# A change to a kernel

A Trainium2 kernel in raw Bass for eight cores. Each change is traced through the code before it is run; then its result is given, and at the end why.

## The inputs

From the reference program:

~~~python
kernel_name = 'mk_hybrid_d1_jaxref_r8_827d92'
~~~

The reference program's inputs, by name, type and shape, before any split over the cores:

~~~text
L0_attn_a_x: float32 [2, 1024, 128]
L0_attn_a_Wq: float32 [128, 128]
L0_attn_a_bq: float32 [128]
L0_attn_a_Wkd: float32 [128, 64]
L0_attn_a_bkd: float32 [64]
L0_attn_a_Wku: float32 [32, 256]
L0_attn_a_bku: float32 [256]
L0_attn_a_Wo: float32 [128, 128]
L0_attn_a_bo: float32 [128]
L0_attn_b_W_q: float32 [128, 128]
L0_attn_b_W_k: float32 [128, 128]
L0_attn_b_W_v: float32 [128, 128]
L0_attn_b_W_o: float32 [128, 128]
L0_attn_b_W_down_kv: float32 [128, 32]
L0_attn_b_W_up_k: float32 [32, 128]
L0_attn_b_W_up_v: float32 [32, 128]
L0_ffn_gate_w: float32 [64, 128]
L0_ffn_gate_bias: float32 [64]
L0_ffn_eg_w: float32 [64, 64, 128]
L0_ffn_eu_w: float32 [64, 64, 128]
L0_ffn_ed_w: float32 [64, 128, 64]
L0_ffn_sg_w: float32 [128, 128]
L0_ffn_su_w: float32 [128, 128]
L0_ffn_sd_w: float32 [128, 128]
~~~

## The kernel

This version passes the check below. Parts that the changes do not touch are left out, as marked.

~~~python
from contextlib import ExitStack
import concourse.bass as bass
from concourse import mybir
F32 = mybir.dt.float32
BF16 = mybir.dt.bfloat16
F16 = mybir.dt.float16
ALU = mybir.AluOpType
ACT = mybir.ActivationFunctionType
AX = mybir.AxisListType
U32 = mybir.dt.uint32
P = 128
B, T, C, H = 2, 1024, 128, 16
D = C // H
CORES = 8
KT = T // P
OWN = B * KT // CORES
PAIRS_OF_TILES = KT // OWN
HG = 4
NG = H // HG
BANK = 512
E, I, TOPK, GROUPS, TOPG = 64, 64, 6, 8, 4
PAIRS = E // 2
LAT = 32
EPS = 1e-5
XS, WS, HS = 16.0, 256.0, 16.0
QS = 16.0
TERMS = 3
LS = 4.0
LROWS = TERMS * LAT
DECAY = 0.01
BELOW = -1e30
# ... lines 32 to 35 left out
PICKED = PAIRS
WU2 = STACKS2 * P + C
KPOS2 = KT + OWN
class Phase:
    def __init__(self, nc, whole, scope, label, like=None):
        self.nc, self.whole, self.scope, self.label = nc, whole, scope, label
        self.sems, self.like = {}, like.sems if like else {}
    def sem(self, *names):
        for n in names:
            if n not in self.sems:
                self.sems[n] = self.like[n] if n in self.like else \
                    self.whole.enter_context(self.nc.semaphore(f"{n}_{self.label}"))
        made = [self.sems[n] for n in names]
        return made if len(made) > 1 else made[0]
    def sb(self, name, shape, dt):
        return self.scope.enter_context(self.nc.sbuf_tensor(f"{name}_{self.label}", shape, dt))
def clear_semaphores(sp, phases):
    numbers = sorted({s.num for ph in phases for s in ph.sems.values()})
    first = numbers[0]
    for n, after in zip(numbers, numbers[1:] + [None]):
        if after != n + 1:
            sp.sem_clear(range(first, n + 1))
            first = after
def kernel_program(nc, ins, spread, out):
    with ExitStack() as whole:
        def keep(s, shape, dt):
            return whole.enter_context(nc.sbuf_tensor(s, shape, dt))
        ps = whole.enter_context(nc.psum_tensor("ps", [P, 8 * BANK], F32))
        def bank(i, n=1):
            return ps[:, i * BANK:(i + n) * BANK]
        phases = {}
        def phase(label, scope, like=None):
            phases[label] = Phase(nc, whole, scope, label, phases.get(like))
            return phases[label]
# ... lines 70 to 91 left out
        ident_loaded, first_loaded, later_loaded, second_loaded = (
            whole.enter_context(nc.semaphore(s)) for s in ("ident_loaded", "first_loaded", "later_loaded", "second_loaded"))
        attn_first = keep("attn_tok", [P, KT, NG, HG, D], F32)
        with ExitStack() as layer:
            def lb(s, shape, dt):
                return layer.enter_context(nc.sbuf_tensor(s, shape, dt))
            q_stack = lb("q_stack", [P, NG, HG, T], F16)
            k_stack = lb("k_stack", [P, NG, T], F16)
            with ExitStack() as scope:
                x_first = scope.enter_context(nc.sbuf_tensor("x_first", [P, KT, C], F32))
                xnT = scope.enter_context(nc.sbuf_tensor("xnT_1", [P, T], F32))
                q_flat = scope.enter_context(nc.sbuf_tensor("q_flat", [P, NG, T], F16))
# ... lines 104 to 115 left out
        with ExitStack() as layer:
            xh, xl = (layer.enter_context(nc.sbuf_tensor(s, [P, T], F16)) for s in ("xh", "xl"))
            score = layer.enter_context(nc.sbuf_tensor("score", [P, KT, E], F32))
            with ExitStack() as scope:
                xnT = scope.enter_context(nc.sbuf_tensor("xnT_2", [P, T], F32))
# ... lines 121 to 126 left out
        with ExitStack() as layer:
            def lb(s, shape, dt):
                return layer.enter_context(nc.sbuf_tensor(s, shape, dt))
# ... lines 130 to 133 left out
            with ExitStack() as scope:
                xnT = attn_first[:, :, :, :, :].rearrange("p t g h d -> p (t g h d)")
                q_flat = scope.enter_context(nc.sbuf_tensor("q_flat2", [P, STACKS2, OWN * P], F16))
# ... lines 137 to 144 left out
            with ExitStack() as scope:
                xnT = scope.enter_context(nc.sbuf_tensor("xnT_4", [P, OWN * P], F32))
# ... lines 147 to 150 left out
LOGITS = 6
def norm_phase(nc, ph, x, tiles, w, xnT, bank, halves=None, attention=None, start=None):
# ... lines 153 to 170 left out
    def some(k):
        return range(per * k, per * (k + 1))
    def part(k):
        return slice(per * k, per * (k + 1))
    def chunk(k):
        return slice(k * width, (k + 1) * width)
    def columns(t):
        return slice(t % per * P, (t % per + 1) * P)
    with nc.Block() as block:
# ... lines 180 to 182 left out
            def _(sp):
                x_tiles = x_in.rearrange("(t p) c -> p t c", p=P)
                for k in range(chunks):
                    sp.dma_start(x[:, part(k), :], x_tiles[:, part(k), :]).then_inc(x_loaded[k], 16)
                for n, (dst, src) in enumerate(first):
                    sp.dma_start(dst.ap(), src).then_inc(first_loaded if n else ident_loaded, 16)
                for dst, src in later:
                    sp.dma_start(dst.ap(), src).then_inc(later_loaded, 16)
                sp.dma_start(x_tok[:, :, :], x_own_order.rearrange("(t p) c -> p t c", p=P)).then_inc(later_loaded, 16)
        @block.vector
        def _(dve):
            def statistics(k):
                if attention:
                    dve.wait_ge(out_ps, k + 1)
                    rows = x[:, part(k), :].rearrange("p t c -> p (t c)")
                    nc.vector.tensor_tensor(rows, rows, bank(2 + k % 2)[:, 0:width], ALU.add).then_inc(added, 1)
                    dve.wait_ge(added, k + 1)
                elif start:
# ... lines 201 to 208 left out
            def normalise(k):
                dve.wait_ge(rstd_ready, k + 1)
                nc.vector.scalar_tensor_tensor(out=ve[:, 3, part(k)], in0=mv[:, part(k), 0], scalar=-1.0,
                                               in1=ve[:, 2, part(k)], op0=ALU.mult, op1=ALU.mult)\
                    .then_inc(shift_ready, 1)
                if k in by_dve:
                    dve.wait_ge(shift_ready, k + 1)
                    for t in some(k):
                        nc.vector.tensor_scalar(xn[:, t, :], x[:, t, :], ve[:, 2, t:t + 1], ve[:, 3, t:t + 1],
                                                ALU.mult, ALU.add).then_inc(xn_ready[k], 1)
            def low_half(k):
                dve.wait_ge(high_ready, k + 1)
                nc.vector.scalar_tensor_tensor(out=halves[1][:, chunk(k)], in0=bank(4 + k)[:, 0:width], scalar=XS,
                                               in1=halves[0][:, chunk(k)], op0=ALU.mult, op1=ALU.subtract)
# ... lines 223 to 232 left out
            def clear_some(n0, n1):
                for n in range(n0, n1):
                    g, h = divmod(2 * n, HG)
                    clear(nc, q_stack[:, g:g + 1, h:h + 2, :])
# ... lines 237 to 248 left out
        def _(pe):
            if attention:
                attn_tok, wo = attention
                def turn(k):
                    for t in some(k):
                        last = nc.tensor.transpose(bank(k % 2)[:, columns(t)],
                                                   attn_tok[:, t].rearrange("p g h d -> p (g h d)"), ident[:, :])
                    last.then_inc(attn_turned, 1)
# ... lines 257 to 266 left out
            def logits(k):
                pe.wait_ge(xnT_ready, k + 1)
                for t in some(k):
                    last = nc.tensor.matmul(bank(LOGITS + k)[:, t % per * E:(t % per + 1) * E], xnT[:, t * P:(t + 1) * P],
                                            w["gate"][:, :], start=True, stop=True)
                last.then_inc(logits_ps, 1)
            for t in range(tiles):
                pe.wait_ge(xn_ready[t // per], t % per + 1)
                nc.tensor.transpose(bank(4 + t // per)[:, columns(t)], xn[:, t, :], ident[:, :]).then_inc(turned, 1)
                if halves and t % per == per - 1 and t >= per:
                    logits(t // per - 1)
# ... lines 278 to 285 left out
            def normalise(k):
                act.wait_ge(shift_ready, k + 1)
                for t in some(k):
                    nc.scalar.activation(xn[:, t, :], x[:, t, :], ACT.Identity, scale=ve[:, 2, t:t + 1],
                                         bias=ve[:, 3, t:t + 1]).then_inc(xn_ready[k], 1)
# ... lines 291 to 305 left out
def clear(nc, stack):
    return nc.gpsimd.memset(stack[:, :, :, :].rearrange("p s h t -> p (s h t)").bitcast(U32), 0)
def project_first(nc, ph, w, xnT, v_group, q_flat, q_stack, k_stack, bank, first):
# ... lines 309 to 318 left out
    RING = 4
# ... lines 320 to 324 left out
    jobs = [(o, g, k) for o in range(2) for g in range(NG) for k in range(chunks)]
    factors, stacks = w["factors"], (q_flat, k_stack)
    def chunk(k):
        return slice(k * BANK, (k + 1) * BANK)
    with nc.Block() as block:
        @block.sync
        def _(sp):
            for g in range(NG):
                sp.wait_ge(stacked, (g + 1) * chunks)
                for h in range(HG):
                    rows = slice(PITCH1 * h, PITCH1 * (h + 1))
                    sp.dma_start(q_stack[rows, g, h, :], q_flat[rows, g, :]).then_inc(placed, 16)
            sp.wait_ge(placed, 16 * NG * HG)
        @block.tensor
# ... lines 339 to 417 left out
def project_second(nc, ph, w, xnT, v_group, q_flat, q_stack, keys, bank):
# ... lines 419 to 429 left out
    VALUES = 4
    value = ph.sb("q_value", [P, VALUES, own], F32)
    q_taken = ph.sb("q_high_of_low_rows", [P, VALUES, own], F16)
    RING, TAKEN = 6, 3
# ... lines 434 to 438 left out
    AGAIN = chunks
    side_ready, side_taken, side_split = ([ph.sem(f"{n}{c}") for c in range(len(pieces))]
                                          for n in ("side_ready", "side_taken", "side_split"))
    jobs = keys.jobs(0)
    factors = w["factors"]
    QB = 2
    def chunk(k):
        return slice(k * BANK, (k + 1) * BANK)
    piece = keys.piece
    def low(of, c):
        return factors[0:of, c:c + 1]
    def key_bank(j):
        return bank(QB + (j + VALUES) % RING)[:, 0:pieces[jobs[j][1]][1]]
    with nc.Block() as block:
        @block.sync
        def _(sp):
            sp.wait_ge(cleared, 1)
            sp.wait_ge(q_stacked, STACKS2)
            for h in range(PER2):
                rows = slice(PITCH2 * h, PITCH2 * (h + 1))
                sp.dma_start(q_stack[rows, :, h, :], q_flat[rows, :, :]).then_inc(placed, 16)
            sp.wait_ge(placed, 16 * PER2)
        @block.tensor
        def _(pe):
            def query(s):
                if s >= VALUES:
                    pe.wait_ge(value_ready, s - VALUES + 1)
                nc.tensor.matmul(bank(QB + s % VALUES)[:, 0:own], w["b_wq"][:, s, :], xnT[:, 0:own], start=True,
                                 stop=True).then_inc(q_ps, 1)
            for k in range(chunks):
                nc.tensor.matmul(bank(k), w["b_wk"][:, :], xnT[:, chunk(k)], start=True, stop=False)
                nc.tensor.matmul(bank(k), w["b_wv"][:, :], xnT[:, chunk(k)], start=False, stop=True).then_inc(kv_ps, 1)
                query(2 * k)
                query(2 * k + 1)
# ... lines 473 to 477 left out
            pe.wait_ge(weight_split, 1)
            for j, (s, c) in enumerate(jobs):
                pe.wait_ge(side_split[c], 1)
                if j == 2:
# ... lines 482 to 490 left out
        def _(act):
            nc.scalar.activation(wu_high[:, :, :], w["b_wu"][:, :, :], ACT.Copy, scale=low(LROWS, MLATW))\
                .then_inc(weight_high, 1)
            def query(s):
                act.wait_ge(value_ready, s + 1)
                if s >= VALUES:
                    act.wait_ge(q_stacked, s - VALUES + 1)
                nc.scalar.activation(q_taken[:, s % VALUES, :], value[:, s % VALUES, :], ACT.Copy, scale=low(P, MQ2))\
                    .then_inc(q_taken_ready, 1)
            def side(c):
                act.wait_ge(side_ready[c], 1)
                nc.scalar.activation(side_high[:, :, piece(c)], sides[:, :, piece(c)], ACT.Copy, scale=low(LROWS, MSIDE))\
                    .then_inc(side_taken[c], 1)
# ... lines 504 to 517 left out
            for s in range(2 * chunks, STACKS2):
                query(s)
            for j, (s, c) in enumerate(jobs):
                act.wait_ge(k_ps, j + 1)
                if j >= TAKEN:
# ... lines 523 to 525 left out
        def _(dve):
# ... lines 527 to 529 left out
            def query(s):
                dve.wait_ge(q_ps, s + 1)
                if s >= VALUES:
                    dve.wait_ge(q_stacked, s - VALUES + 1)
                nc.vector.tensor_tensor(value[:, s % VALUES, :], bank(QB + s % VALUES)[:, 0:own], w["q_decay"][:, :],
                                        ALU.mult).then_inc(value_ready, 1)
            def decay(c):
                n = pieces[c][1]
                latents = raw[:, 0:own] if c == AGAIN else raw[:, piece(c)]
                dve.wait_ge(raw_ready, 1 if c == AGAIN else c + 1)
                nc.vector.tensor_tensor(sides[:, :, piece(c)],
                                        latents.rearrange("p (o n) -> p o n", o=1).broadcast_to([LROWS, 2, n]),
                                        w["k_decay"][:, :, piece(c)], ALU.mult).then_inc(side_ready[c], 1)
            def split(c):
                dve.wait_ge(side_taken[c], 1)
                nc.vector.tensor_tensor(sides3[:, :, piece(c)], sides[:, :, piece(c)], side_high[:, :, piece(c)],
                                        ALU.subtract).then_inc(side_split[c], 1)
# ... lines 547 to 560 left out
            for s in range(2 * chunks + 2, STACKS2):
                query(s)
            for j, (s, c) in enumerate(jobs):
                dve.wait_ge(k_taken_ready, j + 1)
                nc.vector.tensor_tensor(k_stack[:, s, piece(c)], key_bank(j), taken[:, j % TAKEN, 0:pieces[c][1]],
# ... lines 566 to 572 left out
        def _(pool):
            def query(s):
                pool.wait_ge(q_taken_ready, s + 1)
                nc.gpsimd.tensor_tensor(q_flat[:, s, :], value[:, s % VALUES, :], q_taken[:, s % VALUES, :],
                                        ALU.subtract).then_inc(q_stacked, 1)
            clear(nc, q_stack).then_inc(cleared, 1)
            for s in range(2 * chunks):
                query(s)
            pool.wait_ge(plain_taken, 1)
            nc.gpsimd.tensor_tensor(plain3[:, :], raw[:, :], plain_high[:, :], ALU.subtract).then_inc(plain_split, 1)
            for s in range(2 * chunks, STACKS2):
                query(s)
class DecayedKeys:
    TAKEN = 3
    def __init__(self, nc, w, wu, sides3, k_stack):
        self.nc, self.w, self.wu, self.sides3, self.k_stack = nc, w, wu, sides3, k_stack
        self.pieces = [(k * BANK, BANK) for k in range(T // BANK)] + [(T, OWN * P)]
    def jobs(self, g):
        stacks = HG // PER2
        return [(g * stacks + s, c) for c in range(len(self.pieces)) for s in range(stacks)]
    def piece(self, c):
        return slice(self.pieces[c][0], self.pieces[c][0] + self.pieces[c][1])
    def product(self, dst, s, c):
        for side in range(2):
            last = self.nc.tensor.matmul(dst, self.wu[:, side, s * P:(s + 1) * P], self.sides3[:, side, self.piece(c)],
                                         start=side == 0, stop=side == 1)
        return last
    def take(self, dst, src):
        return self.nc.scalar.activation(dst, src, ACT.Identity, scale=self.w["factors"][:, MK2:MK2 + 1],
                                         bias=self.w["factors"][:, CK2:CK2 + 1])
HOP, TRANSFER = 0.2, 4.2
def mixed_order(todo, steps, s_banks, st_banks, probs, first_units):
    free, exps, values, whole = [], [], [], []
    maxima, rows, sums = {}, {}, {}
    keys_done = pe = dve = act = pool = 0.0
    turn = turned_back = n = i = given = 0
    blocks = 1 + max(step[0] for step in steps)
    order = []
    while True:
        def bank_free():
            at = len(free)
            if at < first_units:
                return free[at - s_banks - st_banks] if at >= s_banks + st_banks else 0.0
            return max(free[first_units - 1], free[at - s_banks])
        choices = []
        if turn in maxima:
            choices.append((max(pe, bank_free() + HOP, maxima[turn] + HOP), -1.0, ("MT", turn, 0, 0)))
        if given < len(todo):
            item, (_, _, costs, needs) = todo[given][0], todo[given]
            start = max(pe, bank_free() + HOP, keys_done + HOP if needs else 0.0)
            choices.append((start, dve - start, item))
        if n < len(steps) and n - probs < len(values) and steps[n][0] in rows:
            start = max(pe, exps[-st_banks] + HOP if len(exps) >= st_banks else 0.0, rows[steps[n][0]])
            choices.append((start, act - start, ("ST", n, i, 0)))
        v = len(values)
        if v < n:
            b = steps[v][0]
            start = max(pe, whole[v] + HOP, sums[b - 2] + HOP if b - 2 in sums else 0.0)
            choices.append((start, (probs - (n - v)) * sum(a for _, a in steps[v][1]), ("PV", v, 0, 0)))
        if turned_back in sums:
            choices.append((max(pe, bank_free() + HOP, sums[turned_back] + HOP), 0.4, ("ON", turned_back, 0, 0)))
        if not choices:
            return order
        first = min(start for start, _, _ in choices)
        start, _, item = min((c for c in choices if c[0] <= first + 0.1), key=lambda c: c[1])
        order.append(item)
        kind, a = item[0], item[1]
        if kind in ("S", "K"):
            _, last, (on_pe, on_act, on_dve), _ = todo[given]
            given += 1
            pe = start + on_pe
            if kind == "K":
                act = max(act, pe + HOP) + on_act
                dve = keys_done = max(dve, act + HOP) + on_dve
            else:
                dve = max(dve, pe + HOP) + on_dve
            free.append(dve)
            if last:
                dve += 0.3
                maxima[a] = dve
        elif kind == "MT":
            pe = start + 0.11
            dve = max(dve, pe + HOP) + 0.28
            free.append(dve)
            rows[a] = dve + TRANSFER
            turn += 1
        elif kind == "ON":
            pe = start + 0.45
            dve = max(dve, pe + HOP) + 0.75
            free.append(dve)
            turned_back += 1
        elif kind == "ST":
            _, banks, _, selections, after = steps[n]
            pe = start + banks[i][0]
            act = max(act, pe + HOP, values[n - probs] + HOP if n >= probs else 0.0) + banks[i][1]
            exps.append(act)
            i += 1
            if i == len(banks):
                if selections:
                    pool = max(pool, act + HOP) + 0.64 * selections
                whole.append(pool if selections else act)
                act += after
                n, i = n + 1, 0
        else:
            pe = start + steps[a][2]
            values.append(pe)
            b = steps[a][0]
            if a + 1 == len(steps) or steps[a + 1][0] != b:
                act = max(act, pe + HOP) + 0.6
                sums[b] = act
class CausalScores:
    query_tiles, scale = KT, D ** -0.5 / QS ** 2
    s_banks, ahead, early, lag = 3, 12, 0.6, 2
    def __init__(self, w, q_stack, k_stack):
        self.q_stack, self.k_stack = q_stack, k_stack
    def q(self, g, h):
        return self.q_stack[:, g, h, :]
    def k(self, g, h):
        return self.k_stack[:, g, :]
    def max_row(self, g, h):
        row = PITCH1 * h + ROWS1
        return self.q_stack[row:row + 1, g, h, :]
    def units(self):
        half = KT // 2
        units = []
        for h in range(HG):
            for i in range(half):
                n = (i + 1) * P
                ends = [(i, 0, 0), (i + half, BANK, 1)]
                for some in ([ends] if 2 * n <= BANK else [ends[:1], ends[1:]]):
                    pieces = [(h, tile, k0, k0 + n, x * n) for x, (tile, k0, _) in enumerate(some)]
                    places = [2 * tile + part for tile, _, part in some]
                    units.append((pieces, (h, places, n, ("causal", ALU.add, BANK - n))))
            for i in range(half, KT):
                units.append(([(h, i, 0, BANK, 0)], (h, [2 * i], BANK, None)))
        return units
    def banks(self):
        def seg(j, half, col):
            q0 = max(j * P, half * BANK)
            return j, j, q0, (half + 1) * BANK, col, col if q0 == j * P else None, False
        return [[seg(0, 0, 0)], [seg(0, 1, 0)], [seg(1, 1, 0)], [seg(2, 1, 0)], [seg(3, 1, 0)], [seg(4, 1, 0)],
                [seg(1, 0, 0), seg(3, 0, 384)], [seg(2, 0, 0), seg(6, 1, 256)], [seg(5, 1, 0), seg(7, 1, 384)]]
def attention_phase(nc, ph, scores, w, v_group, attn_tok, bank, later=None, aside=None, keys=None):
    ident = w["ident"]
    units, steps = scores.units(), scores.banks()
    QT = scores.query_tiles
    Q = QT * P
    NU, NS = len(units), len(steps)
    O_BANKS = -(-Q // BANK)
    o_width = min(Q, BANK)
    o_tiles = o_width // P
    MR = HG * QT
    S_BANKS = scores.s_banks
    ST_BANKS = 8 - S_BANKS - O_BANKS
    O_BANK = 8 - O_BANKS
    PROBS = scores.lag + 2
    prob = ph.sb("prob", [P, PROBS, HG, BANK], F32)
    o_sum = ph.sb("o_sum", [P, Q], F32)
    half_max = ph.sb("half_max", [P, HG, QT, 2], F32)
# ... lines 732 to 735 left out
    if aside:
# ... lines 737 to 739 left out
        BATCH = 3
        BATCHES = (PAIRS + 1) // BATCH
        raw = ph.sb("raw_weights", [P, 2, BATCH * 3 * P], F32)
        def halves_of(b):
            part = slice(b * BATCH, (b + 1) * BATCH)
            return (h[:, part, :].rearrange("p e n -> p (e n)") for h in (wh, wl))
    JUNK = S_BANKS + ST_BANKS
# ... lines 747 to 756 left out
    raw_loaded = [ph.sem(f"raw_loaded{b}") for b in range(2)]
    diagonals = [[(diag, after) for *_, diag, after in segs if diag is not None] for segs in steps]
    def selections(n):
        return sum(len(diagonals[i % NS]) for i in range(n))
    last_of_half = {}
    for a, segs in enumerate(steps):
        for n, seg in enumerate(segs):
            last_of_half[seg[2] // BANK] = (a, n)
    cost = {"ST": 1, "PV": 4, "ON": 1}
    AHEAD = scores.ahead
    EARLY = scores.early
    LAG = scores.lag
    def main_of(g):
        items = []
        for s in range(NS if g < NG else LAG):
            behind = (g, s - LAG) if s >= LAG else (g - 1, s - LAG + NS)
            pv = [("PV", *behind, 0)] if behind[0] >= 0 else []
            st = [("ST", g, s, h) for h in range(HG)] if g < NG else []
            items += st[:2] + pv + st[2:]
            if g and s == LAG:
                items += [("ON", g - 1, o, 0) for o in range(O_BANKS)]
        return items
    order = [("S", 0, u, 0) for u in range(NU)] + [("MT", 0, 0, 0)]
    todo = []
    for g in range(1, NG):
        todo += [("K", g, j, 0) for j in range(len(keys.jobs(g)) if keys else 0)]
        todo += [("S", g, u, 0) for u in range(NU)]
    order += todo[:AHEAD]
# ... lines 785 to 788 left out
    for item in main:
# ... lines 790 to 807 left out
    for item in order:
# ... lines 809 to 812 left out
    def slot_bank(n):
        return bank(n % (S_BANKS + ST_BANKS) if n < NU else n % S_BANKS)
    def slots_before(n):
        return n - (S_BANKS + ST_BANKS) + 1 if n < NU else max(NU, n - S_BANKS + 1)
    def last_turn(g):
        return number["ON", g, O_BANKS - 1, 0] + 1
    with nc.Block() as block:
# ... lines 820 to 822 left out
                def load(b):
                    if b >= 2:
                        sp.wait_ge(raw_low, b - 1)
                    sp.dma_start(raw[:, b % 2, :], experts[:, b * BATCH * 3 * P:(b + 1) * BATCH * 3 * P])\
                        .then_inc(raw_loaded[b % 2], 16)
# ... lines 828 to 838 left out
        def _(pe):
            if later:
                pe.wait_ge(later[0], 16 * (later[1] + 1))
            for kind, g, a, b in order:
# ... lines 843 to 867 left out
                elif kind == "ST":
# ... lines 869 to 871 left out
                    if t >= ST_BANKS:
                        pe.wait_ge(exp_done, t - ST_BANKS + 1)
                    dst = bank(S_BANKS + t % ST_BANKS)
                    for j, _, q0, q1, col, _, _ in steps[a]:
# ... lines 876 to 893 left out
        def _(act):
            def copy_out(g):
                act.wait_ge(pv_done, (g + 1) * NS)
                if g:
                    act.wait_ge(slot_full, last_turn(g - 1))
                for o in range(O_BANKS):
                    nc.scalar.activation(o_sum[:, o * o_width:(o + 1) * o_width], bank(O_BANK + o)[:, 0:o_width], ACT.Copy)\
                        .then_inc(o_ready, 1)
            def take_keys(item):
                n, job = number[item], making.index(item)
                act.wait_ge(slot_full, n + 1)
                if job >= keys.TAKEN:
                    act.wait_ge(slot_free, number[making[job - keys.TAKEN]] + 1)
                size = keys.pieces[keys.jobs(item[1])[item[2]][1]][1]
                keys.take(key_taken[:, job % keys.TAKEN, 0:size], slot_bank(n)[:, 0:size]).then_inc(key_taken_ready, 1)
            for g in range(NG):
                for s in range(NS):
                    n = g * NS + s
                    width = sum(q1 - q0 for _, _, q0, q1, _, _, _ in steps[s])
                    if n >= PROBS:
                        act.wait_ge(pv_done, n - PROBS + 1)
                    for h in range(HG):
                        t = n * HG + h
# ... lines 917 to 933 left out
        def pair(of, g, j):
            return of[:, j * OWN:(j + 1) * OWN, g].rearrange("p t h d -> p t (h d)")
        def kept(g, j):
            return partial[:, g == NG - 1, j].rearrange("p t h d -> p t (h d)")
        def own_order(pool, g):
            n = PAIRS_OF_TILES
            def times(to, j, factor):
                return nc.gpsimd.tensor_scalar(to, pair(attn, g, j), w["factors"][:, factor:factor + 1], None, ALU.mult)
# ... lines 942 to 956 left out
        def _(dve):
# ... lines 958 to 962 left out
            def own_order_of_last(dve):
                g, n = NG - 1, PAIRS_OF_TILES
                def plus(to, j, factor, to_add):
                    return nc.vector.scalar_tensor_tensor(
                        out=to, in0=pair(attn, g, j), scalar=w["factors"][:, factor:factor + 1], in1=to_add,
                        op0=ALU.mult, op1=ALU.add)
                def times(to, j, factor):
                    return nc.vector.tensor_scalar(to, pair(attn, g, j), w["factors"][:, factor:factor + 1], None, ALU.mult)
# ... lines 971 to 974 left out
                for j in range(1, n):
                    plus(pair(attn_tok, g, j), 0, SEL + j, kept(g, n - 1 + j))
                    plus(kept(g, j) if j < n - 1 else pair(attn_tok, g, 0), j, SEL + j, kept(g, j - 1)).then_inc(moved[0], 1)
                    dve.wait_ge(moved[0], 1 + j)
            for n, (kind, g, a, b) in enumerate(slots):
                at = slot_bank(n)
                dve.wait_ge(slot_full, n + 1)
                if kind == "S":
                    h, places, width, table = units[a][1]
                    if g and a == 0:
                        dve.wait_ge(max_ready, g)
# ... lines 986 to 989 left out
                    else:
                        name, op, c0 = table
                        for x, place in enumerate(places):
                            last = nc.vector.tensor_tensor_reduce(
                                out=junk[:, n % JUNK, x * width:(x + 1) * width], in0=at[:, x * width:(x + 1) * width],
# ... lines 995 to 1001 left out
                elif kind == "K":
                    job = making.index(slots[n])
                    s, c = keys.jobs(g)[a]
                    size = keys.pieces[c][1]
                    dve.wait_ge(key_taken_ready, job + 1)
                    nc.vector.tensor_tensor(keys.k_stack[:, s, keys.piece(c)], at[:, 0:size],
                                            key_taken[:, job % keys.TAKEN, 0:size], ALU.subtract).then_inc(slot_free, 1)
                elif kind == "MT":
                    nc.vector.tensor_scalar(max_neg[:, g, :], at[0:MR, 0:P], -1.0 / QS ** 2, None, ALU.mult)\
# ... lines 1011 to 1024 left out
        def _(pool):
            def select(n):
                for diag, after in diagonals[n % NS]:
                    pool.wait_ge(exp_done, (n + 1) * HG)
                    tile = prob[:, n % PROBS, :, diag:diag + P]
                    sign = -1 if after else 1
                    nc.gpsimd.affine_select(tile, tile, pattern=[[0, HG], [sign, P]], compare_op=ALU.is_ge, fill=0.0,
                                            base=-1 if after else 0, channel_multiplier=-sign).then_inc(selected, 1)
            def split(b):
                high, low = halves_of(b)
                pool.wait_ge(raw_high, b + 1)
                nc.gpsimd.tensor_tensor(low, raw[:, b % 2, :], high, ALU.subtract).then_inc(raw_low, 1)
            def order_group(g):
                pool.wait_ge(slot_free, number["ON", g, O_BANKS - 1, 0] + 1)
                own_order(pool, g)
            if aside:
                pool.wait_ge(later[0], 16 * (later[1] + 1))
                nc.gpsimd.tensor_tensor(x_tok[:, :, :], x_tok[:, :, :],
                                        w["bo"][:, :].rearrange("p (o c) -> p o c", o=1).broadcast_to([P, KT, C]),
                                        ALU.add)
            for n in range(NG * NS):
                select(n)
                if aside:
                    if n % NS == LAG + 1 and n > NS:
                        order_group(n // NS - 1)
                    if n >= 3 and n % 2 and (n - 3) // 2 < BATCHES:
                        split((n - 3) // 2)
def decayed_attention(nc, ph, w, q_stack, k_stack, v_group, attn_tok, bank, keys):
    ident = w["ident"]
    scale = C ** -0.5 / QS ** 2
    blocks = [(g, i) for g in range(NG) for i in range(OWN)]
    NB = len(blocks)
    S_BANKS, ST_BANKS, O_BANK = 3, 3, 6
    PROBS = 4
    STACKS = HG // PER2
    prob = ph.sb("prob", [P, PROBS, HG, BANK], F32)
    o_sum = ph.sb("o_sum", [P, 2, P], F32)
    half_max = ph.sb("half_max", [P, PER2, STACKS, 2], F32)
    row_max = ph.sb("row_max", [P, HG], F32)
    max_neg = ph.sb("max_neg", [HG, NB, P], F16)
    inverse = ph.sb("inverse", [P, NB, HG], F32)
    junk = ph.sb("junk", [P, S_BANKS + ST_BANKS, BANK], BF16)
    key_taken = ph.sb("k_high_of_low_rows", [P, keys.TAKEN, BANK], F16)
    (slot_full, slot_free, st_full, exp_done, pv_done, o_ready, max_ready, inverse_ready, selected, key_taken_ready) = ph.sem(
        "slot_full", "slot_free", "st_full", "exp_done", "pv_done", "o_ready", "max_ready", "inverse_ready", "selected",
        "key_taken_ready")
    max_loaded = [ph.sem(f"max_loaded{b}") for b in range(NB)]
    def q(g, h):
        return q_stack[:, g * STACKS + h // PER2, h % PER2, :]
    def k(g, h):
        return k_stack[:, g * STACKS + h // PER2, :]
    def pieces(i, part):
        cut, end = (i + 1) * P, OWN * P
        if part:
            return [(BANK, T, 0)]
        return [(0, cut, 0)] + ([(T + cut, T + end, cut)] if cut < end else []) + [(end, BANK, end)]
    units = [(h, part) for h in range(HG) for part in range(2)]
    def segments(i):
        return [(i, i), (KT + i, i), (KT + 1, 1) if i == 0 else (0, 0)] + [(j, j) for j in range(OWN, KT)]
    steps = []
    for b, (g, i) in enumerate(blocks):
        some = segments(i)
        steps += [(b, 0, [[(h, *some[x], x * P) for x in range(4)] for h in range(HG)]),
                  (b, 1, [[(h, *some[x], (x - 4) * P) for x in range(4, 8)] for h in range(HG)]),
                  (b, 2, [[(h, *some[8], h * P) for h in range(HG)]])]
    PARTS = 3
    NS = len(steps)
    exps_before = [0]
    for _, _, some in steps:
        exps_before.append(exps_before[-1] + len(some))
    def selects_before(n):
        return 2 * -(-n // PARTS)
    def columns(k):
        return 0.42e-3 * k
    todo = []
    for b, (g, i) in enumerate(blocks):
        if b and i == 0:
            for j, (s, c) in enumerate(keys.jobs(g)):
                size = keys.pieces[c][1]
                todo.append((("K", g, j, 0), False, (2 * columns(size), 0.1 + 1.1e-3 * size, 0.1 + 1.1e-3 * size), False))
        for u in range(len(units)):
            todo.append((("S", b, u, 0), u == len(units) - 1, (columns(BANK + (0 if u % 2 else (1 - i) * P)), 0.0, 0.61),
                         b and i == 0 and u == 0))
    timed = [(b, [(columns(BANK), 0.48)] * len(some), columns(BANK) * 4 * len(some) / HG, 2 * (s == 0), 0.0)
             for b, s, some in steps]
    order = mixed_order(todo, timed, S_BANKS, ST_BANKS, PROBS, len(units))
    slots = [item for item in order if item[0] in ("S", "K", "MT", "ON")]
    number = {item: n for n, item in enumerate(slots)}
    making = [item for item in order if item[0] == "K"]
    last_made = {g: [item for item in making if item[1] == g][-1] for g in range(1, NG)}
    NU = len(units)
    def slot_bank(n):
        return bank(n % (S_BANKS + ST_BANKS) if n < NU else n % S_BANKS)
    def slots_before(n):
        return n - (S_BANKS + ST_BANKS) + 1 if n < NU else max(NU, n - S_BANKS + 1)
    with nc.Block() as block:
        @block.sync
        def _(sp):
            for b, (g, i) in enumerate(blocks):
                sp.wait_ge(slot_free, number["MT", b, 0, 0] + 1)
                for x in range(PER2):
                    row = PITCH2 * x + ROWS2
                    sp.dma_start(q_stack[row:row + 1, g * STACKS:(g + 1) * STACKS, x, i * P:(i + 1) * P],
                                 max_neg[x * STACKS:(x + 1) * STACKS, b, :]).then_inc(max_loaded[b], 16)
        @block.tensor
        def _(pe):
            for kind, a, u, _ in order:
                if kind in ("S", "K", "MT", "ON"):
                    n = number[kind, a, u, 0]
                    at = slot_bank(n)
                    if slots_before(n) > 0:
                        pe.wait_ge(slot_free, slots_before(n))
                if kind == "K":
                    s, c = keys.jobs(a)[u]
                    keys.product(at[:, 0:keys.pieces[c][1]], s, c).then_inc(slot_full, 1)
                elif kind == "S":
                    g, i = blocks[a]
                    if g and i == 0 and u == 0:
                        pe.wait_ge(slot_free, number[last_made[g]] + 1)
                    h, part = units[u]
                    for k0, k1, col in pieces(i, part):
                        last = nc.tensor.matmul(at[:, col:col + k1 - k0], q(g, h)[:, i * P:(i + 1) * P], k(g, h)[:, k0:k1],
# ... lines 1147 to 1154 left out
                elif kind == "ST":
                    b, s, some = steps[a]
                    g, i = blocks[b]
                    if s == 0 and u == 0:
                        pe.wait_ge(max_loaded[b], 16 * PER2)
                    t = exps_before[a] + u
                    if t >= ST_BANKS:
                        pe.wait_ge(exp_done, t - ST_BANKS + 1)
                    dst = bank(S_BANKS + t % ST_BANKS)
                    for h, j, _, col in some[u]:
                        last = nc.tensor.matmul(dst[:, col:col + P], k(g, h)[:, j * P:(j + 1) * P],
                                                q(g, h)[:, i * P:(i + 1) * P], start=True, stop=True)
                    last.then_inc(st_full, 1)
                else:
                    b, s, some = steps[a]
                    g, i = blocks[b]
                    if s == 0 and b >= 2:
                        pe.wait_ge(o_ready, b - 1)
                    pe.wait_ge(exp_done, exps_before[a + 1])
                    pe.wait_ge(selected, selects_before(a + 1))
                    flat = [(col // P if s < 2 else 0, h, jv, x, col) for x, segs in enumerate(some) for h, _, jv, col in segs]
                    for place, h, jv, x, col in sorted(flat):
                        last = nc.tensor.matmul(
                            bank(O_BANK + b % 2)[32 * h:32 * h + 32, 0:P], v_group[:, jv, g, h, :],
                            prob[:, a % PROBS, x, col:col + P], start=s == 0 and place == 0, stop=s == PARTS - 1,
                            skip_group_check=True)
                    last.then_inc(pv_done, 1)
        @block.scalar
        def _(act):
            def copy_out(b):
                act.wait_ge(pv_done, PARTS * (b + 1))
                if b >= 2:
                    act.wait_ge(slot_full, number["ON", b - 2, 0, 0] + 1)
                nc.scalar.activation(o_sum[:, b % 2, :], bank(O_BANK + b % 2)[:, 0:P], ACT.Copy).then_inc(o_ready, 1)
            def take_keys(item):
                n, job = number[item], making.index(item)
                act.wait_ge(slot_full, n + 1)
                if job >= keys.TAKEN:
                    act.wait_ge(slot_free, number[making[job - keys.TAKEN]] + 1)
                size = keys.pieces[keys.jobs(item[1])[item[2]][1]][1]
                keys.take(key_taken[:, job % keys.TAKEN, 0:size], slot_bank(n)[:, 0:size]).then_inc(key_taken_ready, 1)
            for item in order:
                kind, n, i, _ = item
                if kind == "K":
                    take_keys(item)
                elif kind == "ST":
                    t = exps_before[n] + i
                    if n >= PROBS and i == 0:
                        act.wait_ge(pv_done, n - PROBS + 1)
                    act.wait_ge(st_full, t + 1)
                    nc.scalar.activation(prob[:, n % PROBS, i, :], bank(S_BANKS + t % ST_BANKS), ACT.Exp, scale=scale)\
                        .then_inc(exp_done, 1)
                elif kind == "PV" and n % PARTS == PARTS - 1:
                    copy_out(n // PARTS)
        @block.vector
        def _(dve):
            turns = 0
            for n, (kind, a, u, _) in enumerate(slots):
                at = slot_bank(n)
                dve.wait_ge(slot_full, n + 1)
                if kind == "S":
                    g, i = blocks[a]
                    h, part = units[u]
                    if a and u == 0:
                        dve.wait_ge(max_ready, a)
# ... lines 1220 to 1222 left out
                    else:
                        c0 = 3 * P - i * P
                        last = nc.vector.tensor_tensor_reduce(
                            out=junk[:, n % (S_BANKS + ST_BANKS), :], in0=at, in1=w["diagonal"][:, c0:c0 + BANK], scale=1.0,
                            scalar=-3e38, op0=ALU.mult, op1=ALU.max, accum_out=place)
                    last.then_inc(slot_free, 1)
# ... lines 1229 to 1232 left out
                elif kind == "K":
# ... lines 1234 to 1237 left out
                    nc.vector.tensor_tensor(k_stack[:, s, keys.piece(c)], at[:, 0:size],
                                            key_taken[:, job % keys.TAKEN, 0:size], ALU.subtract).then_inc(slot_free, 1)
                elif kind == "MT":
                    nc.vector.tensor_scalar(max_neg[:, a, :], at[0:HG, 0:P], -1.0 / QS ** 2, None, ALU.mult)\
# ... lines 1242 to 1253 left out
        def _(pool):
            for n in range(0, NS, PARTS):
                pool.wait_ge(exp_done, exps_before[n + 1])
                for after in range(2):
                    tile = prob[:, n % PROBS, :, after * P:(after + 1) * P]
                    sign = -1 if after else 1
                    nc.gpsimd.affine_select(tile, tile, pattern=[[0, HG], [sign, P]], compare_op=ALU.is_ge, fill=0.0,
                                            base=-1 if after else 0, channel_multiplier=-sign).then_inc(selected, 1)
def split_product(nc, dst, high_w, low_w, high, low, first, last):
    nc.tensor.matmul(dst, high_w, low, start=first, stop=False)
    nc.tensor.matmul(dst, low_w, high, start=False, stop=False)
    return nc.tensor.matmul(dst, high_w, high, start=False, stop=last)
def moe_phase(nc, ph, w, x_tok, tiles, xh, xl, score, wh, wl, bank, out=None, loads=None, over=()):
# ... lines 1267 to 1270 left out
    SG, SE = 8 - TOPG, 8 - TOPK
    BIG = 1e30
# ... lines 1273 to 1282 left out
    RING, LAG = 4, 3
# ... lines 1284 to 1289 left out
    ACC, GATE, UP, WEIGHT = 0, 2, 4, 6
# ... lines 1291 to 1295 left out
    order = [PAIRS] + list(range(PAIRS))
    units = [(p, k) for k in range(chunks) for p in order]
    NU, UNITS = len(units), len(order)
    picks = [u for u, (p, k) in enumerate(units) if p < PAIRS]
    EARLY_STEPS = 4
    TURN = UNITS // 2
    OUTPUT = LAG + 2
    def chunk(k):
        return slice(k * width, (k + 1) * width)
# ... lines 1305 to 1315 left out
    def turn_bank(kind, n):
        return bank(WEIGHT + turns.index((kind, n)) % 2)
    with nc.Block() as block:
        @block.sync
        def _(sp):
# ... lines 1321 to 1326 left out
            if loads:
                sp.wait_ge(loaded, 16 * len(some))
            if out is not None:
                rows = out.rearrange("(t p) c -> p t c", p=P)
# ... lines 1331 to 1337 left out
            def product(dst, p, m, high, low, first, last):
                cols = slice(m * P, (m + 1) * P)
                return split_product(nc, dst, wh[:, p, cols], wl[:, p, cols], high, low, first, last)
            def down(u):
                p, k = units[u]
                pe.wait_ge(low_done, u + 1)
                product(bank(ACC + k)[:, 0:width], p, 2, hh[:, u % RING, :], hl[:, u % RING, :], p == PAIRS,
                        p == PAIRS - 1).then_inc(down_done, 1)
            def bank_free(kind, n):
                at = turns.index((kind, n))
                if at >= 2:
                    before, m = turns[at - 2]
                    if before == "P":
                        pe.wait_ge(hidden_done, m + 1)
                    elif before == "W":
                        pe.wait_ge(comb_ready, m + 1)
                    else:
                        pe.wait_ge(added, m + 1)
            def turn_weights(k):
                bank_free("W", k)
                pe.wait_ge(weights_ready, k + 1)
                for t in range(per):
                    last = nc.tensor.transpose(turn_bank("W", k).bitcast(F16)[:, t * P:(t + 1) * P],
                                               halves[:, per * k + t].rearrange("p m e -> p (m e)"), ident_h[:, :])
                last.then_inc(comb_ps, 1)
            def pick(u):
                p, k = units[u]
                bank_free("P", u)
                pe.wait_ge(comb_ready, k + 1)
                nc.tensor.matmul(turn_bank("P", u)[:, 0:width], w["pick"][:, p, :], comb[:, chunk(k)], start=True, stop=True)\
                    .then_inc(weight_ps, 1)
            def turn_sums(k):
                bank_free("T", k)
                pe.wait_ge(y_ready, k + 1)
                for t in range(per * k, per * (k + 1)):
                    last = nc.tensor.transpose(turn_bank("T", k)[:, t % per * P:(t % per + 1) * P],
                                               yT[:, t * P:(t + 1) * P], ident[:, :])
                last.then_inc(turned, 1)
# ... lines 1376 to 1400 left out
            def high(u):
                act.wait_ge(hidden_done, u + 1)
                if u >= RING:
                    act.wait_ge(down_done, u - RING + 1)
                nc.scalar.activation(hh[:, u % RING, :], hidden[:, u % RING, :], ACT.Copy).then_inc(high_done, 1)
            def copy_weights(k):
                act.wait_ge(comb_ps, k + 1)
                nc.scalar.activation(comb[:, chunk(k)], turn_bank("W", k).bitcast(F16)[:, 0:width], ACT.Copy)\
                    .then_inc(comb_ready, 1)
            def copy_sums(k):
                act.wait_ge(down_done, UNITS * (k + 1))
                nc.scalar.activation(yT[:, chunk(k)], bank(ACC + k)[:, 0:width], ACT.Copy, scale=1.0 / (HS * WS))\
                    .then_inc(y_ready, 1)
# ... lines 1414 to 1430 left out
        def _(dve):
            links = 0
            def link(ins_):
                nonlocal links
                links += 1
                ins_.then_inc(step, 1)
                dve.wait_ge(step, links)
# ... lines 1438 to 1489 left out
            def shared(u):
                dve.wait_ge(up_ps, u + 1)
                dve.wait_ge(silu_done, u + 1)
                nc.vector.scalar_tensor_tensor(out=gated[:, u % RING, :], in0=bank(UP + u % 2)[:, 0:width],
                                               scalar=HS / (XS * WS), in1=act_g[:, u % RING, :], op0=ALU.mult,
                                               op1=ALU.mult).then_inc(gated_done, 1)
                dve.wait_ge(gated_done, u + 1)
                if u >= RING:
                    dve.wait_ge(low_done, u - RING + 1)
                nc.vector.tensor_copy(hidden[:, u % RING, :], gated[:, u % RING, :]).then_inc(hidden_done, 1)
            def weighted(u):
                dve.wait_ge(up_ps, u + 1)
                dve.wait_ge(silu_done, u + 1)
                nc.vector.scalar_tensor_tensor(out=gated[:, u % RING, :], in0=bank(UP + u % 2)[:, 0:width],
                                               scalar=1.0 / (XS * WS), in1=act_g[:, u % RING, :], op0=ALU.mult,
                                               op1=ALU.mult).then_inc(gated_done, 1)
                dve.wait_ge(gated_done, u + 1)
                dve.wait_ge(weight_ps, picks.index(u) + 1)
                if u >= RING:
                    dve.wait_ge(low_done, u - RING + 1)
                nc.vector.tensor_tensor(hidden[:, u % RING, :], turn_bank("P", u)[:, 0:width], gated[:, u % RING, :], ALU.mult)\
                    .then_inc(hidden_done, 1)
            def add_sums(k):
                dve.wait_ge(turned, k + 1)
                rows = x_tok[:, per * k:per * (k + 1), :].rearrange("p t c -> p (t c)")
                nc.vector.tensor_tensor(rows, rows, turn_bank("T", k)[:, 0:width], ALU.add).then_inc(added, 1)
            for n, _ in enumerate(route(0)):
                if n == EARLY_STEPS:
# ... lines 1518 to 1531 left out
        def _(pool):
            nc.gpsimd.memset(best[:, :, GROUPS:], BIG).then_inc(filled, 1)
            nc.gpsimd.memset(masked[:, :, E:], BIG).then_inc(filled, 1)
            for u in range(NU):
                pool.wait_ge(high_done, u + 1)
                if u >= RING:
                    pool.wait_ge(down_done, u - RING + 1)
                nc.gpsimd.tensor_tensor(hl[:, u % RING, :], hidden[:, u % RING, :], hh[:, u % RING, :], ALU.subtract)\
                    .then_inc(low_done, 1)
def kernel(**inputs):
# ... lines 1542 to 1544 left out
    def get(n):
        return np.asarray(inputs[n])
    def in_rows(a, heads, pitch, copies):
        a = a.reshape(a.shape[:-1] + (H // heads, heads, 1, D))
        a = np.concatenate([a] * copies, -2).reshape(a.shape[:-2] + (copies * D,))
        a = np.concatenate([a, np.zeros(a.shape[:-1] + (pitch - copies * D,), np.float32)], -1)
        return a.reshape(a.shape[:-3] + (H // heads, heads * pitch))
    def low_rows(kept, heads, pitch, copies):
        one = np.zeros((heads, pitch), np.float32)
        for r in range(copies):
            one[:, r * D:(r + 1) * D] = r % TERMS == kept
        return one.reshape(-1)
# ... lines 1557 to 1566 left out
    def bias_rows(b, kept, top):
        rows = in_rows(b, HG, PITCH1, TERMS)
        rows.reshape(NG, HG, PITCH1)[:, :, ROWS1] = top
        low = np.where(low_rows(kept, HG, PITCH1, TERMS) > 0, rows, np.zeros_like(rows))
        return [rows, low]
# ... lines 1572 to 1576 left out
    def one_side(side):
        rows = in_rows(get("L0_attn_b_W_up_k"), PER2, PITCH2 // 2, TERMS).reshape(LAT, STACKS2, PER2, PITCH2 // 2)
        pad = np.zeros((LAT, STACKS2, PER2, PITCH2), np.float32)
        pad[..., side * TERMS * D:(side + 1) * TERMS * D] = rows[..., :TERMS * D]
        return np.concatenate([pad.reshape(LAT, -1), get("L0_attn_b_W_up_v")], 1)
# ... lines 1582 to 1584 left out
    def up(a, s):
        return np.concatenate([get(a).reshape(PAIRS, P, C), get(s)[None]]).transpose(0, 2, 1)
# ... lines 1587 to 1601 left out
    def side_rows(before, after):
        one = np.concatenate([np.repeat(before[None], TERMS * D, 0), np.repeat(after[None], TERMS * D, 0),
                              np.zeros((PITCH2 - ROWS2, len(before)))])
        return (QS * np.concatenate([one] * PER2)).astype(np.float32)
# ... lines 1606 to 1616 left out
        before = np.concatenate([np.full(n, j <= own) for j in places] + [np.zeros(n)])
# ... lines 1618 to 1633 left out
    ins = {key[3:]: nc.dram_tensor(key, a.shape, mybir.dt.from_np(a.dtype), kind="ExternalInput").ap()
           for key, a in feeds[0].items()}
    out = nc.dram_tensor("out_0", (OWN * P, C), F32, kind="ExternalOutput").ap()
    spread = nc.dram_tensor("routing_weights", (E, T), F32, kind="Internal").ap()
# ... lines 1638 to 1641 left out
~~~

## The check

Each version is built for the chip and then run in the instruction-level simulator with its race detector on. The run must end, and the outputs must be finite and agree with the reference within bounds. A version can fail by a data race, a semaphore race, a deadlock, NaN or inf, wrong values, a read of memory that it has not written, or a refusal by the build. The simulator fills memory that was never written with NaN and refuses most reads of bytes that still belong to an earlier tile.

## Change 1, to the kernel above

~~~diff
--- before.py
+++ after.py
@@ -600,8 +600,8 @@
     def take(self, dst, src):
         return self.nc.scalar.activation(dst, src, ACT.Identity, scale=self.w["factors"][:, MK2:MK2 + 1],
                                          bias=self.w["factors"][:, CK2:CK2 + 1])
-HOP, TRANSFER = 0.2, 4.2
-def mixed_order(todo, steps, s_banks, st_banks, probs, first_units):
+HOP = 0.2
+def mixed_order(todo, steps, s_banks, st_banks, probs, first_units, transfer, lead):
     free, exps, values, whole = [], [], [], []
     maxima, rows, sums = {}, {}, {}
     keys_done = pe = dve = act = pool = 0.0
@@ -620,7 +620,7 @@
         if given < len(todo):
             item, (_, _, costs, needs) = todo[given][0], todo[given]
             start = max(pe, bank_free() + HOP, keys_done + HOP if needs else 0.0)
-            choices.append((start, dve - start, item))
+            choices.append((start, dve - start - lead, item))
         if n < len(steps) and n - probs < len(values) and steps[n][0] in rows:
             start = max(pe, exps[-st_banks] + HOP if len(exps) >= st_banks else 0.0, rows[steps[n][0]])
             choices.append((start, act - start, ("ST", n, i, 0)))
@@ -654,7 +654,7 @@
             pe = start + 0.11
             dve = max(dve, pe + HOP) + 0.28
             free.append(dve)
-            rows[a] = dve + TRANSFER
+            rows[a] = dve + transfer
             turn += 1
         elif kind == "ON":
             pe = start + 0.45
@@ -1054,7 +1054,7 @@
     scale = C ** -0.5 / QS ** 2
     blocks = [(g, i) for g in range(NG) for i in range(OWN)]
     NB = len(blocks)
-    S_BANKS, ST_BANKS, O_BANK = 3, 3, 6
+    S_BANKS, ST_BANKS, O_BANK = 4, 2, 6
     PROBS = 4
     STACKS = HG // PER2
     prob = ph.sb("prob", [P, PROBS, HG, BANK], F32)
@@ -1098,16 +1098,16 @@
         return 0.42e-3 * k
     todo = []
     for b, (g, i) in enumerate(blocks):
-        if b and i == 0:
-            for j, (s, c) in enumerate(keys.jobs(g)):
+        if i and g + 1 < NG:
+            for j, (s, c) in enumerate(keys.jobs(g + 1)):
                 size = keys.pieces[c][1]
-                todo.append((("K", g, j, 0), False, (2 * columns(size), 0.1 + 1.1e-3 * size, 0.1 + 1.1e-3 * size), False))
+                todo.append((("K", g + 1, j, 0), False, (2 * columns(size), 0.1 + 1.1e-3 * size, 0.1 + 1.1e-3 * size), False))
         for u in range(len(units)):
             todo.append((("S", b, u, 0), u == len(units) - 1, (columns(BANK + (0 if u % 2 else (1 - i) * P)), 0.0, 0.61),
                          b and i == 0 and u == 0))
     timed = [(b, [(columns(BANK), 0.48)] * len(some), columns(BANK) * 4 * len(some) / HG, 2 * (s == 0), 0.0)
              for b, s, some in steps]
-    order = mixed_order(todo, timed, S_BANKS, ST_BANKS, PROBS, len(units))
+    order = mixed_order(todo, timed, S_BANKS, ST_BANKS, PROBS, len(units), 3.2, 2.0)
     slots = [item for item in order if item[0] in ("S", "K", "MT", "ON")]
     number = {item: n for n, item in enumerate(slots)}
     making = [item for item in order if item[0] == "K"]
~~~

### Trace

1. The diff, hunk by hunk.
 - `HOP = 0.2`; `mixed_order` gains `transfer` and `lead`.
 - The "S"/"K" choice key becomes `dve - start - lead`.
 - `rows[a] = dve + transfer`, with 3.2 in place of 4.2.
 - `S_BANKS, ST_BANKS, O_BANK = 4, 2, 6`: slots in banks 0-3, ST in banks 4-5, O in banks 6-7.
 - The K jobs of group g+1 are queued before the S units of block (g, 1). They touch `k_stack`, `key_taken`, `slot_full`, `slot_free`.
 - The call passes 3.2 and 2.0, so the common order of PE, ACT and DVE changes.

2. Slot banks. Are slots reused too early? NU = 8. Slots 0-5 take banks 0-5, slot 6 takes bank 0 after `slot_free` 1, and slot 7 takes bank 1 after 2. For n >= 8 the bank is n%4 and the wait is max(8, n-3). Slot 12 (bank 0) waits for 9, so slot 8 is free. Slot 31 waits for 28, so slot 27 is free. Slots are freed by DVE in slot order. The first eight are S of block 0, since `todo` begins with them and MT needs `maxima[0]`. Closed.

3. ST banks. t = 0 and 1 use banks 4 and 5, which slots 4 and 5 used, and have no `exp_done` wait. `pe.wait_ge(max_loaded[b], 16 * PER2)` comes first; its DMA follows `slot_free` of MT, which is after slots 4 and 5. From t = 2 the wait is `exp_done` t-1, which releases bank t%2. Closed.

4. Early keys. Could K of g+1 overwrite keys still being read? `jobs(g)` gives stacks `g * stacks + s`, and `k(g, h)` reads `g * STACKS + h // PER2`. The groups use disjoint stacks. S of group g+1 still waits for `number[last_made[g + 1]] + 1`. The ring of three in `key_taken` waits for `making[job - keys.TAKEN]`. Closed.

5. Now the order itself. ACT runs `copy_out(b)` at the last PV of block b and there waits `slot_full` for `("ON", b - 2, 0, 0)`. Does `mixed_order` force ON(b-2) ahead of that? The PV choice uses only `whole[v]` and `sums[b - 2]`; nothing requires that ON(b-2) was chosen. Its place rests on the keys and the modelled times alone: ON has 0.4, S/K have `dve - start - 2.0`.

6. S against ON in steady state. Both start at `max(pe, bank_free() + HOP)`, so they meet in the same 0.1 window once `sums` is old. With four banks, three S remain outstanding when a bank frees: dve - start is about 3*0.61 - 0.2 = 1.63, and the key is -0.37. The smaller key wins, so S beats ON. The 0.3 at a block's end gives at most about 1.93, still under 2.4. A later PE start only lowers the key. Before, with three banks and no lead, the key was about 1.02 and ON won. So during S stretches ON is passed over.

7. Where can ON still win? An S held by `needs` might start later, but its keys are now finished a block before, so no gap opens. In a K stretch ACT is shared with exps, so dve can run ahead. D = 8, so PITCH2 of 64 appears to hold 48 rows plus the maximum, PER2 = 2, and a group has six K: four of 512 and two of 256 columns. K of 512 costs about 0.66 on ACT and on DVE.

8. The K stretch after S(2), with the end of S(2) as 0. S(2) takes about 5.5. K0 starts at -1.93 and dve becomes 0.66. K1 at -1.32 has key -0.02, and dve becomes 1.33. At -0.1 K3 likely has a key above 0.4, so ON(0) with 0.4 is taken and dve is 3.25. At 0.86 MT(2) wins with -1, and dve is 3.53. K3 at 1.56 then has key -0.03; K4 and K5 have about -0.5 and -0.75; the following S have -0.1 to -0.4. One ON fits in a K stretch.

9. The next ones. sums[1] arrives near 6, after that stretch, so ON(1) waits until the K stretch after S(4), near 15.5. By the same arithmetic that stretch admits one ON, namely ON(1). ON(2), available near 12.6, stays behind it, since `turned_back` goes in order. The last K jobs are those of g = 3, queued before S(5); block 7 adds none because `g + 1 < NG` is false. So ON(2) stays back through S(5), S(6) and S(7), until `todo` is nearly used up. Ignored PV time on PE only raises start and makes ON rarer.

10. Earlier blocks: `copy_out(2)` needs ON(0), placed at -0.1, well ahead. `copy_out(3)` needs ON(1), placed near 15.4, ahead of PV(3, last) near 20.

11. `copy_out(4)` needs ON(2). With the end of S(4) as 0, S(5) ends near 10; ST(4) runs about 6.7 to 11.5, and PV(4, last) is near 12. ST(5) runs about 14 to 19. S(6) ends near 15.5, S(7) near 21, and the last S is issued near 18 to 19. So about eight ST of block 5 stand between PV(4, last) and ON(2).

12. Does that stop the machine? ACT stands at `act.wait_ge(slot_full, number["ON", b - 2, 0, 0] + 1)`. Exps placed after PV(4, last) are behind it. PE issues two ST past the last finished exp; the third waits for `exp_done` at t-1, which ACT can no longer give. PE therefore never reaches ON(2). The wait is circular. `o_ready` and `selected` give no way round, and DVE stops at its next `slot_full`.

13. Lines 1147 to 1154, which issue MT and ON, are left out; the loop order and ACT's wait are shown. The remaining doubt is the hand simulation: a second ON admitted in the last K stretch would let block 4 through, and ON(3) would then probably come just in time.

14. Weighing: banks, keys and rings close. The lead of 2.0 lets S overtake ON for whole blocks while ACT waits for ON two blocks back. The forecast is a deadlock among PE, ACT and DVE, around the copy-out of block 4.

Verdict before the run: it deadlocks (chance of passing: 25 in 100).

### Result

The version deadlocked.

~~~text
DeadlockException: Deadlock detected!
simulate(): machine quiescent with 58 timeline(s) still parked — deadlock:
  core 0 I-5051: parked on SemWait { wait: SyncWait { sync_type: semaphore, id: 136, ant_name: Some("slot_free_attention1"), wait_mode: sem_ge_imm, wait_value: Some(76), wait_reg: None }, receive_overhead_ns: 0 }
  core 0 I-5536: parked on SemWait { wait: SyncWait { sync_type: semaphore, id: 138, ant_name: Some("exp_done_attention1"), wait_mode: sem_ge_imm, wait_value: Some(30), wait_reg: None }, receive_overhead_ns: 29 }
~~~

## Trying a fix

Steps 5 and 12 found this fault, one copy-out early. `exp_done_attention1` 30 is PE's wait at t = 31, inside block 3, so ACT likely stands in `copy_out(2)`, needing ON(0). `slot_free_attention1` 76 is likely sync awaiting MT(5). The order must place ON(b-2) before block b's last PV.

~~~diff
--- before.py
+++ after.py
@@ -626,10 +626,12 @@
             choices.append((start, act - start, ("ST", n, i, 0)))
         v = len(values)
-        if v < n:
+        held = v < n and steps[v][0] - 2 >= turned_back and (v + 1 == len(steps) or steps[v + 1][0] != steps[v][0])
+        if v < n and not held:
             b = steps[v][0]
             start = max(pe, whole[v] + HOP, sums[b - 2] + HOP if b - 2 in sums else 0.0)
             choices.append((start, (probs - (n - v)) * sum(a for _, a in steps[v][1]), ("PV", v, 0, 0)))
         if turned_back in sums:
-            choices.append((max(pe, bank_free() + HOP, sums[turned_back] + HOP), 0.4, ("ON", turned_back, 0, 0)))
+            choices.append((max(pe, bank_free() + HOP, sums[turned_back] + HOP), -3.0 if held else 0.4,
+                            ("ON", turned_back, 0, 0)))
         if not choices:
             return order
~~~

The last PV of block b is not offered until `turned_back` exceeds b-2, and ON then carries key -3.0 against S. The blocks up to b-2 already have `sums`, so ON is always on offer and the list cannot run empty. Every wait of `copy_out` then points backward in the common order. The risk is a wait in the left-out MT and ON lines, or a race from early keys or four slot banks that the deadlock hid. Chance of passing: 84 in 100.

The patched version passed the check.

The run confirms that the patched order removes the deadlock; it was not run on a chip. The cure keeps the lead, early keys and four slot banks, giving up S's precedence while a last PV is held. "one copy-out early" is false: step 12 stood at block 4, two copy-outs later. "The order must place ON(b-2) before block b's last PV" is stricter than need be: PE can still issue the two ST that ACT's finished exps allow, so an ON(b-2) standing among them would also do. The patch takes the simpler, sufficient order. The try never tested the -3.0 key alone. `o_sum` with more buffers, and a later wait, would be another place, but with fewer buffers than blocks it would only let ON lag further: the generator would still have to bound that lag.

## Why change 1 failed

The rule comes from the code: where engines follow one common order, a wait that names an item standing earlier in it cannot close a cycle. A wait on a later item hangs if the engine that issues that item must first wait for the waiting one. Here ACT waits for ON(b-2) at the last PV of block b, and PE needs a further exp before it reaches that ON. Before the change only the keys and the modelled times kept ON(b-2) early enough, with three slot banks and no lead. A chip would hang too (not run): the semaphore waits are circular.

The trace in hindsight. The forecast was right. Steps 5, 6 and 12 decided it: PV does not require ON, S outranks ON, and the ACT and PE waits close a cycle.

The block was wrong. Step 8 "ON(0) with 0.4 is taken" and step 10 "well ahead" are false: 29 exps were done, and the one wait there on a slot not yet issued is that of `copy_out(2)` on ON(0). Step 14 "the copy-out of block 4" is therefore false: it is block 2. Steps 11 and 12 place the cycle at PV(4, last) and ON(2), which is false with it; the form of the cycle in step 12 holds. Step 8 "One ON fits in a K stretch" is false of the stretch it worked, which took none. Step 9 "that stretch admits one ON, namely ON(1)" and step 10 "placed near 15.4" lose their ground, since `turned_back` goes in order and ON(0) was still to come.

Step 7 guessed PER2 and the six K jobs from left-out constants. Step 13's doubt was about block 4, which the failing run never reached, so that result does not test it. The patched version passed whole, so step 4's early keys and the four banks of steps 2 and 3 stand.

To carry over. When a change alters the priorities or bank counts of a greedy instruction order, check for each cross-engine wait that the generator itself forces the awaited item ahead of the waiting one, or at least ahead of the first point where its engine needs the waiting engine; an order that held only through the old keys can become a cycle.
